# A change to a kernel

A Trainium2 kernel in Tile for eight cores. Each change is traced through the code before it is run; then its result is given, and at the end why.

## The inputs

From the reference program:

~~~python
kernel_name = 'mk_perceiver_d1_seqx_r2_49ff15'
~~~

The reference program's inputs, by name, type and shape, before any split over the cores:

~~~text
x: bfloat16 [1, 512, 512]
ctx_768: bfloat16 [1, 8192, 384]
L0_xattn_Wq: bfloat16 [512, 1024]
L0_xattn_Wk: bfloat16 [384, 1024]
L0_xattn_Wv: bfloat16 [384, 1024]
L0_xattn_Wo: bfloat16 [1024, 512]
L0_xattn_bo: bfloat16 [512]
L0_attn_Wq: bfloat16 [512, 512]
L0_attn_Wk: bfloat16 [512, 512]
L0_attn_Wv: bfloat16 [512, 512]
L0_attn_Wo: bfloat16 [512, 512]
L0_ffn_router_w: bfloat16 [512, 8]
L0_ffn_w_in: bfloat16 [8, 512, 512]
L0_ffn_b_in: bfloat16 [8, 512]
L0_ffn_w_out: bfloat16 [8, 512, 512]
L0_ffn_b_out: bfloat16 [8, 512]
~~~

## The kernel

This version passes the check below. Lines that stand in the diff are not repeated here, as marked.

~~~python
import math
import ml_dtypes
import numpy as np
import concourse.bass as bass
import concourse.tile as tile
from concourse import mybir
BF = mybir.dt.bfloat16
F32 = mybir.dt.float32
ACT = mybir.ActivationFunctionType
ALU = mybir.AluOpType
GROUPS = [list(range(8))]
NC = 8
EPS = 1e-5
BIG = 3.0e38
def input_shard_spec():
    ax = ("core_a", "core_b", "hbm")
    return {
        "x": (None, ax, None),
        "ctx_768": (None, ax, None),
        "L0_attn_Wq": (ax, None),
        "L0_attn_Wk": (ax, None),
        "L0_attn_Wv": (ax, None),
        "L0_attn_Wo": (ax, None),
    }
def _tables():
    bf = ml_dtypes.bfloat16
    cst = np.zeros((128, 272), np.float32)
    cst[:, 0:128] = np.eye(128)
    for r in range(8):
        for xx in range(16):
            cst[16 * r + xx, 128 + xx] = 1.0
    cst[:, 144:272] = 1.0
    inv = (1.0 / 10000.0 ** (np.arange(0, 32, 2, dtype=np.float32) / np.float32(32))).astype(np.float32)
    pos = np.arange(512, dtype=np.float32)
    fr = np.outer(pos, inv).astype(np.float32)
    cos, sin = np.cos(fr), np.sin(fr)
    rope = np.zeros((8, 128, 4, 64), np.float32)
    sc = -1.0 / math.sqrt(32.0)
    for d in range(128):
        j = d % 32
        f = j % 16
        sg = -1.0 if j < 16 else 1.0
        for r in range(8):
            p = slice(64 * r, 64 * r + 64)
            rope[r, d, 0] = cos[p, f]
            rope[r, d, 1] = sg * sin[p, f]
            rope[r, d, 2] = cos[p, f] * sc
            rope[r, d, 3] = sg * sin[p, f] * sc
    mask = np.zeros((8, 128, 4, 8, 16), np.float32)
    t, r, xx = np.meshgrid(np.arange(4), np.arange(8), np.arange(16), indexing="ij")
    tok = 64 * r + 16 * t + xx
    for c in range(8):
        for i in range(128):
            mask[c, i] = np.where(tok > 64 * c + i % 64, BIG, 0.0)
    return cst.astype(bf), rope.reshape(8, 128, 256), mask.reshape(8, 128, 512).astype(bf)
class Kernel:
    def __init__(self, tc, ins, outs):
        self.tc, self.nc, self.ins, self.outs = tc, tc.nc, ins, outs
    def load(self):
        nc, sp, ins = self.nc, self.sp, self.ins
        cst, rope, mask = _tables()
# ... lines 62 to 163 stand in the diff
            (recv,) = cc.sems
            inc = cc.remote_dma_broadcast_einops(dst, src, remote_sem=recv, **kw)
# ... lines 166 to 172 stand in the diff
        for g in range(2):
            for c in range(4):
                o = (4 * g + c) * 128
                nc.tensor.transpose(ps[:, o : o + 128], self.aw[:, g, 128 * c : 128 * c + 128], self.ident)
        nc.vector.tensor_copy(wt[:, 0].rearrange("p c o -> p (c o)"), ps[:, 0:512])
        nc.vector.tensor_copy(wt[:, 2].rearrange("p c o -> p (c o)"), ps[:, 512:1024])
        sv = wt[:, 0].rearrange("p c (h u j) -> p (c h) u j", u=2, j=16)
# ... lines 180 to 197 stand in the diff
        nc = self.nc
# ... lines 199 to 341 stand in the diff
        self.x2 = sp.tile([64, 512], F32, tag="xb", name="x2")
# ... lines 343 to 352 stand in the diff
        nc.vector.tensor_scalar(nm[:], top[:, 0:1], -1.0, None, ALU.mult)
        ex = sp.tile([64, 8], F32, name="ex")
        es = sp.tile([64, 1], F32, name="es")
        nc.scalar.activation(out=ex[:], in_=lg[0:64, 0:8], func=ACT.Exp, bias=nm[:], accum_out=es[:])
        mk = sp.tile([64, 8], F32, name="mk")
        nc.vector.scalar_tensor_tensor(out=mk[:], in0=lg[0:64, 0:8], scalar=top[:, 1:2], in1=ex[:], op0=ALU.is_ge, op1=ALU.mult)
        er = sp.tile([64, 1], F32, name="er")
# ... lines 360 to 391 stand in the diff
                e = 2 * b + u
# ... lines 393 to 405 stand in the diff
            self.load()
# ... lines 407 to 413 stand in the diff
def kernel(tc: tile.TileContext, ins: dict, outs: list) -> None:
    Kernel(tc, ins, outs).run()
~~~

## The check

Each version is built for the chip and then run in the instruction-level simulator with its race detector on. The run must end, and the outputs must be finite and agree with the reference within bounds. A version can fail by a data race, a semaphore race, a deadlock, NaN or inf, wrong values, a read of memory that it has not written, or a refusal by the build. The simulator fills memory that was never written with NaN and refuses most reads of bytes that still belong to an earlier tile. Tile gives a tile its slot at its first write; tiles of one tag take their slots in the order in which the code first writes them, while other ready work may be reordered; a deadlock over slots is found when the kernel is built.

## Change 1, to the kernel above

~~~diff
--- before.py
+++ after.py
@@ -62,102 +62,141 @@
         cst_d = nc.inline_tensor(cst, name="cst_tab")
         rope_d = nc.inline_tensor(rope, name="rope_tab")
         mask_d = nc.inline_tensor(mask, name="mask_tab")
-        S = nc.sync
+        S, A = nc.sync, nc.scalar
+        pid = nc.sync.partition_id()
         self.x0 = sp.tile([64, 512], BF, name="x0")
         S.dma_start(out=self.x0[:], in_=ins["x"][0])
         self.cst = sp.tile([128, 272], BF, name="cst")
-        nc.scalar.dma_start(out=self.cst[:], in_=cst_d[:, :])
+        A.dma_start(out=self.cst[:], in_=cst_d[:, :])
         self.ctx = [sp.tile([128, 4, 384], BF, tag="cx", name=f"ctx{i}", bufs=2) for i in range(2)]
         cv = ins["ctx_768"][0].rearrange("(k p) c -> p k c", p=128)
-        for i in range(2):
-            S.dma_start(out=self.ctx[i][:], in_=cv[:, 4 * i : 4 * i + 4, :])
+        wqv = ins["L0_xattn_Wq"][:, :].rearrange("(c p) n -> p c n", p=128)
+        wkv = ins["L0_xattn_Wk"][:, :].rearrange("(c p) n -> p c n", p=128)
+        wvv = ins["L0_xattn_Wv"][:, :].rearrange("(c p) n -> p c n", p=128)
         self.wq = sp.tile([128, 4, 1024], BF, tag="wq", name="wq")
-        nc.scalar.dma_start(out=self.wq[:], in_=ins["L0_xattn_Wq"][:, :].rearrange("(c p) n -> p c n", p=128))
-        self.wk = sp.tile([128, 3, 1024], BF, name="wk")
-        S.dma_start(out=self.wk[:], in_=ins["L0_xattn_Wk"][:, :].rearrange("(c p) n -> p c n", p=128))
-        self.wv = sp.tile([128, 3, 1024], BF, name="wv")
-        S.dma_start(out=self.wv[:], in_=ins["L0_xattn_Wv"][:, :].rearrange("(c p) n -> p c n", p=128))
+        self.wk = [sp.tile([128, 3, n], BF, name=f"wk{n}") for n in (256, 768)]
+        self.wv = [sp.tile([128, 3, n], BF, name=f"wv{n}") for n in (256, 768)]
+        S.dma_start(out=self.ctx[0][:], in_=cv[:, 0:4, :])
+        A.dma_start(out=self.wk[0][:], in_=wkv[:, :, 0:256])
+        S.dma_start(out=self.ctx[1][:], in_=cv[:, 4:8, :])
+        A.dma_start(out=self.wq[:, :, 0:512], in_=wqv[:, :, 0:512])
+        S.dma_start(out=self.wv[0][:], in_=wvv[:, :, 0:256])
+        A.dma_start(out=self.wq[:, :, 512:1024], in_=wqv[:, :, 512:1024])
+        S.dma_start(out=self.wk[1][:], in_=wkv[:, :, 256:1024])
+        S.dma_start(out=self.wv[1][:], in_=wvv[:, :, 256:1024])
         self.aw = sp.tile([128, 2, 512], BF, name="aw")
         for k, n in enumerate(("Wq", "Wk", "Wv", "Wo")):
             S.dma_start(out=self.aw[64 * (k % 2) : 64 * (k % 2) + 64, k // 2, :], in_=ins[f"L0_attn_{n}"][:, :])
-        self.bo = sp.tile([64, 512], BF, name="bo")
+        self.bo = sp.tile([64, 512], BF, tag="xn", name="bo")
         S.dma_start(out=self.bo[:], in_=ins["L0_xattn_bo"][:].unsqueeze(0).to_broadcast([64, 512]))
-        self.wo = sp.tile([128, 8, 512], BF, name="wo")
-        S.dma_start(out=self.wo[:], in_=ins["L0_xattn_Wo"][:, :].rearrange("(c p) n -> p c n", p=128))
-        pid = nc.sync.partition_id()
         self.rope = sp.tile([128, 4, 64], F32, name="rope")
         S.dma_start(out=self.rope[:].rearrange("p a b -> p (a b)"), in_=rope_d[bass.ds(pid, 1), :, :].rearrange("o p f -> (o p) f"))
         self.mask = sp.tile([128, 512], BF, name="mask")
         S.dma_start(out=self.mask[:], in_=mask_d[bass.ds(pid, 1), :, :].rearrange("o p f -> (o p) f"))
-        self.wr = sp.tile([128, 4, 8], BF, name="wr")
-        S.dma_start(out=self.wr[:], in_=ins["L0_ffn_router_w"][:, :].rearrange("(c p) n -> p c n", p=128))
-        self.bin = sp.tile([8, 512], BF, name="bin")
-        S.dma_start(out=self.bin[:], in_=ins["L0_ffn_b_in"][:, :])
-        self.bout = sp.tile([8, 512], BF, name="bout")
-        S.dma_start(out=self.bout[:], in_=ins["L0_ffn_b_out"][:, :])
-        self.win, self.wout = [], []
-        for e in range(8):
-            w = sp.tile([128, 4, 512], BF, name=f"win{e}")
-            S.dma_start(out=w[:], in_=ins["L0_ffn_w_in"][e].rearrange("(c p) n -> p c n", p=128))
-            self.win.append(w)
-        for e in range(8):
-            w = sp.tile([128, 4, 512], BF, name=f"wout{e}")
-            S.dma_start(out=w[:], in_=ins["L0_ffn_w_out"][e].rearrange("(c p) n -> p c n", p=128))
-            self.wout.append(w)
+        self.wrb = sp.tile([128, 4, 8], BF, name="wrb")
+        S.dma_start(out=self.wrb[:], in_=ins["L0_ffn_router_w"][:, :].rearrange("(c p) n -> p c n", p=128))
+        self.bin = sp.tile([128, 512], BF, name="bin")
+        nc.gpsimd.memset(self.bin[:], 0.0)
+        S.dma_start(out=self.bin[0:8, :], in_=ins["L0_ffn_b_in"][:, :])
+        self.bout = sp.tile([128, 512], BF, name="bout")
+        nc.gpsimd.memset(self.bout[:], 0.0)
+        S.dma_start(out=self.bout[0:8, :], in_=ins["L0_ffn_b_out"][:, :])
+        self.wo = sp.tile([128, 8, 512], BF, name="wo")
+        self.win = [sp.tile([128, 4, 512], BF, name=f"win{e}") for e in range(8)]
+        self.wout = [sp.tile([128, 4, 512], BF, name=f"wout{e}") for e in range(6)]
+        wov = ins["L0_xattn_Wo"][:, :].rearrange("(c p) n -> p c n", p=128)
+        self.bulk = [(self.wo[:, 0:4, :], wov[:, 0:4, :]), (self.wo[:, 4:8, :], wov[:, 4:8, :])]
+        self.bulk += [(self.win[e][:], ins["L0_ffn_w_in"][e].rearrange("(c p) n -> p c n", p=128)) for e in range(8)]
+        self.bulk += [(self.wout[e][:], ins["L0_ffn_w_out"][e].rearrange("(c p) n -> p c n", p=128)) for e in range(6)]
         self.ident = self.cst[:, 0:128]
         self.sel = self.cst[:, 128:144]
-        self.ones = self.cst[:, 144:272]
         self.mhalf = sp.tile([128, 1], F32, name="mhalf")
         nc.gpsimd.memset(self.mhalf[:], -0.5)
+        self.id32 = sp.tile([64, 64], F32, name="id32")
+        nc.gpsimd.tensor_copy(self.id32[:], self.cst[0:64, 0:64])
+        self.wr = sp.tile([128, 4, 8], F32, name="wr")
+        nc.gpsimd.tensor_copy(self.wr[:], self.wrb[:])
+    def late_weights(self):
+        w = self.sp.tile([128, 2, 4, 512], BF, tag="wq", name="wout67")
+        for e in (6, 7):
+            self.wout.append(w[:, e - 6])
+            self.bulk.append((w[:, e - 6], self.ins["L0_ffn_w_out"][e].rearrange("(c p) n -> p c n", p=128)))
+    def load_bulk(self, behind):
+        if not self.bulk:
+            return
+        dst, src = self.bulk.pop(0)
+        d = self.nc.sync.dma_start(out=dst, in_=src)
+        self.after(d, behind)
+    def after(self, late, early):
+        self.tc.add_manual_dep(late.ins, early.ins.name, mybir.DependencyInfo(mybir.DependencyClass.Sync, mybir.DependencyReason.DATA), reason="paced load")
+    def wcol(self, w, c, j):
+        return w[0][:, c, 128 * j : 128 * j + 128] if j < 2 else w[1][:, c, 128 * j - 256 : 128 * j - 128]
     def kvbank(self, dt=F32):
-        return self.pp.tile([128, 512 if dt is F32 else 1024], dt, tag="kv", name="kvb", bufs=2)
+        return self.pp.tile([128, 512 if dt is F32 else 1024], dt, tag="kv", name="kvb", bufs=1)
     def sbank(self):
-        return self.pp.tile([128, 2, 512], F32, tag="s", name="sb", bufs=2)
-    def obank(self, a):
-        return self.pp.tile([128, 512], F32, tag=f"o{a}", name=f"ob{a}", bufs=1)
-    def layernorm(self, src, tag):
+        return self.pp.tile([128, 2, 512], F32, tag="s", name="sb", bufs=3)
+    def obank(self):
+        return self.pp.tile([128, 512], F32, tag="o", name="ob", bufs=1)
+    def warm(self, n, cols=512):
+        if n:
+            d = self.sbank()
+            for _ in range(n):
+                self.nc.tensor.matmul(d[:, 0, 0:cols], lhsT=self.wo[:, 0, 0:128], rhs=self.wo[:, 1, 0:cols], start=True, stop=True)
+    def layernorm(self, src, tag, fp32=False, bank=None, fill=0):
         nc, sp = self.nc, self.sp
         st = sp.tile([64, 6], F32, name=f"st{tag}")
         nc.vector.bn_stats(out=st[:], in_=src)
         mv = sp.tile([64, 2], F32, name=f"mv{tag}")
         nc.vector.bn_aggr(out=mv[:], in_=st[:])
         ve = sp.tile([64, 1], F32, name=f"ve{tag}")
-        nc.gpsimd.tensor_scalar(ve[:], mv[:, 1:2], EPS, None, ALU.add)
+        nc.vector.tensor_scalar(ve[:], mv[:, 1:2], EPS, None, ALU.add)
         rs = sp.tile([64, 1], F32, name=f"rs{tag}")
         nc.gpsimd.tensor_tensor(rs[:], ve[:], self.mhalf[0:64, :], op=ALU.pow)
-        xn = sp.tile([64, 512], BF, tag="xn", name="xn")
+        dt = F32 if fp32 else BF
+        xn = sp.tile([64, 512], dt, tag="xf" if fp32 else "xn", name=f"xn{tag}")
         nc.vector.tensor_scalar(xn[:], src, mv[:, 0:1], rs[:], ALU.subtract, ALU.mult)
-        ps = self.kvbank(BF)
+        if fill:
+            self.warm(fill)
+        ps = self.kvbank(dt)
+        ident = self.id32[:] if fp32 else self.ident[0:64, 0:64]
         for c in range(4):
-            nc.tensor.transpose(ps[:, 64 * c : 64 * c + 64], xn[:, 128 * c : 128 * c + 128], self.ident[0:64, 0:64])
+            nc.tensor.transpose(ps[:, 64 * c : 64 * c + 64], xn[:, 128 * c : 128 * c + 128], ident)
         xt = sp.tile([128, 4, 64], BF, name=f"xt{tag}")
         nc.vector.tensor_copy(xt[:].rearrange("p c t -> p (c t)"), ps[:, 0:256])
-        return xt
+        if not fp32:
+            return xt
+        x32 = sp.tile([128, 4, 64], F32, name=f"x32{tag}")
+        nc.scalar.copy(x32[:].rearrange("p c t -> p (c t)"), ps[:, 0:256])
+        return xt, x32
     def front(self):
         nc, sp = self.nc, self.sp
-        xt = self.layernorm(self.x0[:], "a")
-        ps = self.kvbank()
-        for d in range(8):
-            for c in range(4):
-                nc.tensor.matmul(ps[:, 64 * d : 64 * d + 64], lhsT=self.wq[:, c, 128 * d : 128 * d + 128], rhs=xt[:, c, :], start=c == 0, stop=c == 3)
-        qm = sp.tile([128, 512], BF, name="qm")
-        nc.vector.tensor_copy(qm[:], ps[:])
-        self.qall = sp.tile([128, 8, 512], BF, name="qall")
-        self.allgather(self.qall[:], qm[:])
         self.xb = sp.tile([64, 512], F32, tag="xb", name="xb")
         nc.gpsimd.tensor_tensor(self.xb[:], self.x0[:], self.bo[:], op=ALU.add)
+        xt = self.layernorm(self.x0[:], "a")
+        self.qall = []
+        ps = self.sbank()
+        for h in range(2):
+            for d in range(4):
+                for c in range(4):
+                    nc.tensor.matmul(ps[:, h, 64 * d : 64 * d + 64], lhsT=self.wq[:, c, 512 * h + 128 * d : 512 * h + 128 * d + 128], rhs=xt[:, c, :], start=c == 0, stop=c == 3)
+            qm = sp.tile([128, 256], BF, name=f"qm{h}")
+            nc.vector.tensor_copy(qm[:], ps[:, h, 0:256])
+            qa = sp.tile([128, 8, 256], BF, name=f"qall{h}")
+            self.allgather(qa[:], qm[:])
+            self.qall.append(qa)
     def ctx_transpose(self):
         nc, sp = self.nc, self.sp
         self.ctxT = [sp.tile([128, 3, 512], BF, name=f"ctxT{i}") for i in range(2)]
         for i in range(2):
+            ps = self.sbank()[:].rearrange("p a n -> p (a n)").bitcast(BF)
             for c in range(3):
-                ps = self.kvbank(BF)
                 for k in range(4):
-                    nc.tensor.transpose(ps[:, 128 * k : 128 * k + 128], self.ctx[i][:, k, 128 * c : 128 * c + 128], self.ident)
+                    o = 512 * c + 128 * k
+                    nc.tensor.transpose(ps[:, o : o + 128], self.ctx[i][:, k, 128 * c : 128 * c + 128], self.ident)
                 if c % 2 == 0:
-                    nc.vector.tensor_copy(self.ctxT[i][:, c, :], ps[:, 0:512])
+                    nc.vector.tensor_copy(self.ctxT[i][:, c, :], ps[:, 512 * c : 512 * c + 512])
                 else:
-                    nc.scalar.copy(self.ctxT[i][:, c, :], ps[:, 0:512])
+                    nc.scalar.copy(self.ctxT[i][:, c, :], ps[:, 512 * c : 512 * c + 512])
     def exchange(self, dst, src, **kw):
         tc = self.tc
         with tc.collective(replica_groups=GROUPS, shared_outs=[dst], sems=1) as cc:
@@ -166,7 +205,7 @@
             cc.wait_inc(recv, inc, acquire=[dst])
     def allgather(self, dst, src):
         self.exchange(dst, src, repeat="R p f -> S p R f")
-    def weights_exchange(self):
+    def weights_exchange(self, cc):
         nc, sp = self.nc, self.sp
         wt = sp.tile([128, 3, 4, 128], BF, name="wt")
         ps = self.kvbank(BF)
@@ -180,18 +219,16 @@
         dv = wt[:, 1].rearrange("p c (h u j) -> p (c h) u j", u=2, j=16)
         nc.gpsimd.tensor_copy(dv[:, :, 0, :], sv[:, :, 1, :])
         nc.gpsimd.tensor_copy(dv[:, :, 1, :], sv[:, :, 0, :])
-        self.wt = sp.tile([128, 3, 4, 2, 512], BF, name="wtall")
         dv = self.wt[:].rearrange("p g c w (r o) -> p (g c w) r o", r=8)
         sv = wt[:].rearrange("p g c (w o) -> p (g c w) o", w=2)
-        with self.tc.collective(replica_groups=GROUPS, shared_outs=[self.wt[:]], sems=2) as cc:
-            for h in range(2):
-                inc = cc.remote_dma_broadcast_einops(dv[:, 12 * h : 12 * h + 12], sv[:, 12 * h : 12 * h + 12], remote_sem=cc.sems[h], repeat="R p m o -> S p m R o")
-                cc.wait_inc(cc.sems[h], inc, acquire=[self.wt[:]])
+        for h in range(2):
+            inc = cc.remote_dma_broadcast_einops(dv[:, 12 * h : 12 * h + 12], sv[:, 12 * h : 12 * h + 12], remote_sem=cc.sems[8 + h], repeat="R p m o -> S p m R o")
+            cc.wait_inc(cc.sems[8 + h], inc, acquire=[self.wt[:]])
     def proj_k(self, j, i):
         nc = self.nc
         ps = self.kvbank()
         for c in range(3):
-            nc.tensor.matmul(ps[:], lhsT=self.wk[:, c, 128 * j : 128 * j + 128], rhs=self.ctxT[i][:, c, :], start=c == 0, stop=c == 2)
+            nc.tensor.matmul(ps[:], lhsT=self.wcol(self.wk, c, j), rhs=self.ctxT[i][:, c, :], start=c == 0, stop=c == 2)
         self.KT[j, i] = self.sp.tile([128, 512], BF, tag=f"KT{i}", name=f"KT{i}", bufs=2)
         nc.vector.tensor_copy(self.KT[j, i][:], ps[:])
     def proj_v(self, j, i):
@@ -199,143 +236,197 @@
         ps = self.kvbank()
         for k in range(4):
             for c in range(3):
-                nc.tensor.matmul(ps[:, 128 * k : 128 * k + 128], lhsT=self.ctxT[i][:, c, 128 * k : 128 * k + 128], rhs=self.wv[:, c, 128 * j : 128 * j + 128], start=c == 0, stop=c == 2)
+                nc.tensor.matmul(ps[:, 128 * k : 128 * k + 128], lhsT=self.ctxT[i][:, c, 128 * k : 128 * k + 128], rhs=self.wcol(self.wv, c, j), start=c == 0, stop=c == 2)
         self.V[j, i] = self.sp.tile([128, 4, 2, 65], BF, tag=f"V{i}", name=f"V{i}", bufs=2)
         nc.gpsimd.memset(self.V[j, i][:, :, :, 64:65], 1.0)
         nc.vector.tensor_copy(self.V[j, i][:, :, :, 0:64], ps[:].rearrange("p (k a d) -> p k a d", k=4, a=2))
     def alloc_kv(self):
-        nc, sp = self.nc, self.sp
+        sp = self.sp
         self.KT, self.V = {}, {}
-        self.recv = [sp.tile([128, 4, 130], BF, name=f"recv{j}") for j in range(8)]
+        self.recv = [sp.tile([128, 4, 256], BF, name=f"recv{j}") for j in range(8)]
+        self.wt = sp.tile([128, 3, 4, 2, 512], BF, tag="wt", name="wtall")
         self.OT = [sp.tile([128, 64], BF, name=f"OT{j}") for j in range(8)]
-        self.rinv = sp.tile([128, 8, 64], F32, name="rinv")
-    def scores(self, j, k):
-        nc = self.nc
+    def qk(self, u):
+        nc = self.nc
+        j, hq, kp = u // 8, (u // 4) % 2, u % 4
         s = self.sbank()
-        for a in range(2):
-            p = slice(64 * a, 64 * a + 64)
-            q = self.qall[p, :, 64 * j : 64 * j + 64].rearrange("p r (t x) -> p t r x", t=4)
-            nc.tensor.matmul(s[:, a, :], lhsT=self.KT[j, k // 4][p, 128 * (k % 4) : 128 * (k % 4) + 128], rhs=q, start=True, stop=True)
-        P = self.sp.tile([128, 2, 512], BF, tag="P", name="P", bufs=3)
-        nc.scalar.activation(out=P[:], in_=s[:], func=ACT.Exp, scale=0.125)
-        return P
-    def pv(self, j, k, P, O):
-        nc = self.nc
-        for a in range(2):
+        for i in range(2):
+            k = 2 * kp + i
+            for a in range(2):
+                p = slice(64 * a, 64 * a + 64)
+                q = self.qall[j // 4][p, :, 64 * (j % 4) + 32 * hq : 64 * (j % 4) + 32 * hq + 32].rearrange("p r (t x) -> p t r x", t=2)
+                nc.tensor.matmul(s[:, a, 256 * i : 256 * i + 256], lhsT=self.KT[j, k // 4][p, 128 * (k % 4) : 128 * (k % 4) + 128], rhs=q, start=True, stop=True)
+        P = self.sp.tile([128, 2, 512], BF, tag="P", name="P", bufs=4)
+        self.exps[u] = nc.scalar.activation(out=P[:], in_=s[:], func=ACT.Exp, scale=0.125)
+        self.P[u] = P
+    def pv(self, u, cc):
+        nc = self.nc
+        j, hq, kp = u // 8, (u // 4) % 2, u % 4
+        if kp == 0:
+            self.O = self.obank()
+        P, O = self.P.pop(u), self.O
+        for i in range(2):
+            k = 2 * kp + i
+            for a in range(2):
+                for t in range(2):
+                    o = 65 * (2 * t + a)
+                    nc.tensor.matmul(O[:, o : o + 65], lhsT=P[:, a, 256 * i + 128 * t : 256 * i + 128 * t + 128], rhs=self.V[j, k // 4][:, k % 4, a, :], start=(k == 0 and a == 0 and t == 0), stop=(k == 7), skip_group_check=True)
+        if kp == 3:
+            if hq == 0:
+                self.osb = self.sp.tile([128, 4, 4, 64], BF, tag="osb", name="osb", bufs=2)
+            osb = self.osb
+            ov = O[:, 0:260].rearrange("p (t a f) -> p t a f", t=2, a=2)
+            nc.vector.tensor_copy(osb[:, 2 * hq : 2 * hq + 2, 0:2, :], ov[:, :, :, 0:64])
+            nc.vector.tensor_copy(osb[:, 2 * hq : 2 * hq + 2, 2:4, :], ov[:, :, :, 64:65].to_broadcast([128, 2, 2, 64]))
+            if hq == 1:
+                inc = cc.remote_dma_broadcast_einops(self.recv[j][:], osb[:].rearrange("p t a f -> p t (a f)"), remote_sem=cc.sems[j], rearrange="R (S p) t f -> S (R p) t f")
+                cc.wait_inc(cc.sems[j], inc, acquire=[self.recv[j][:]])
+    def combine(self, j):
+        nc = self.nc
+        ps = self.kvbank()
+        r = self.recv[j]
+        for g in (1, 0):
             for t in range(4):
-                nc.tensor.matmul(O[a][:, 65 * t : 65 * t + 65], lhsT=P[:, a, 128 * t : 128 * t + 128], rhs=self.V[j, k // 4][:, k % 4, a, :], start=(k == 0 and t == 0), stop=(k == 7), skip_group_check=True)
-    def send_o(self, j, O, cc):
-        nc = self.nc
-        osb = self.sp.tile([128, 4, 130], BF, tag="osb", name="osb", bufs=3)
-        for a in range(2):
-            nc.vector.tensor_copy(osb[:, :, 64 * a : 64 * a + 64], O[a][:, 0:260].rearrange("p (t f) -> p t f", t=4)[:, :, 0:64])
-            nc.vector.tensor_copy(osb[:, :, 128 + a : 129 + a], O[a][:, 0:260].rearrange("p (t f) -> p t f", t=4)[:, :, 64:65])
-        inc = cc.remote_dma_broadcast_einops(self.recv[j][:], osb[:], remote_sem=cc.sems[j], rearrange="R (S p) t f -> S (R p) t f")
-        cc.wait_inc(cc.sems[j], inc, acquire=[self.recv[j][:]])
-    def combine(self, j):
-        nc = self.nc
-        ps = self.kvbank()
-        r = self.recv[j][:]
-        for t in range(4):
-            for a in range(2):
-                nc.tensor.matmul(ps[64 * a : 64 * a + 64, 64 + 16 * t : 80 + 16 * t], lhsT=r[:, t, 128 + a : 129 + a].to_broadcast([128, 64]), rhs=self.sel, start=True, stop=True)
-        for t in range(4):
-            nc.tensor.matmul(ps[:, 16 * t : 16 * t + 16], lhsT=r[:, t, 0:128], rhs=self.sel, start=True, stop=True)
-        nc.vector.reciprocal(self.rinv[:, j, :], ps[:, 64:128])
-        nc.vector.tensor_tensor(self.OT[j][:], ps[:, 0:64], self.rinv[:, j, :], op=ALU.mult)
+                nc.tensor.matmul(ps[:, 64 * g + 16 * t : 64 * g + 16 * t + 16], lhsT=r[:, t, 128 * g : 128 * g + 128], rhs=self.sel, start=True, stop=True)
+        rinv = self.sp.tile([128, 64], F32, tag="rinv", name="rinv", bufs=2)
+        if True:
+            cb = self.sp.tile([128, 128], F32, tag="comb", name="comb", bufs=2)
+            nc.vector.tensor_copy(cb[:], ps[:, 0:128])
+            nc.vector.reciprocal(rinv[:], cb[:, 64:128])
+            nc.vector.tensor_tensor(self.OT[j][:], cb[:, 0:64], rinv[:], op=ALU.mult)
     def cross(self):
         nc, tc = self.nc, self.tc
+        self.exps, self.P = {}, {}
         for i in range(2):
             self.proj_k(0, i)
+        for i in range(2):
             self.proj_v(0, i)
-        with tc.collective(replica_groups=GROUPS, shared_outs=[r[:] for r in self.recv], sems=8) as cc:
-            prev = None
-            for j in range(8):
-                O = [self.obank(a) for a in range(2)]
-                for k in range(8):
-                    P = self.scores(j, k)
-                    if prev is not None:
-                        self.pv(*prev)
-                        if prev[1] == 7:
-                            self.send_o(prev[0], prev[3], cc)
-                    prev = (j, k, P, O)
-                    if j < 7 and k in (1, 2, 3, 4):
-                        (self.proj_k if k < 3 else self.proj_v)(j + 1, (k + 1) % 2)
-                    if j > 0 and k == 6:
+        with tc.collective(replica_groups=GROUPS, shared_outs=[r[:] for r in self.recv] + [self.wt[:]], sems=10) as cc:
+            with tc.manual_schedule(engines={mybir.EngineType.PE}):
+                self.qk(0)
+                for s in range(32):
+                    j, r = s // 4, s % 4
+                    for u in (2 * s + 1, 2 * s + 2):
+                        if u < 64:
+                            self.qk(u)
+                    if r == 2 and j > 0:
                         self.combine(j - 1)
-                if j == 7:
-                    self.wops = self.kvbank()
-                    for m in range(7):
-                        self.wo_mm(m)
-            self.pv(*prev)
-            self.send_o(prev[0], prev[3], cc)
-        self.combine(7)
+                    if s > 0:
+                        self.pv(2 * s - 1, cc)
+                    if j < 7:
+                        (self.proj_k if r < 2 else self.proj_v)(j + 1, r % 2)
+                    elif r == 3:
+                        self.wops = self.kvbank()
+                        for m in range(7):
+                            self.wo_mm(m)
+                    self.pv(2 * s, cc)
+                    if s == 5:
+                        self.weights_exchange(cc)
+                    if s >= 2:
+                        self.load_bulk(self.exps[2 * s])
+                self.pv(63, cc)
+        self.combine7()
+    def combine7(self):
+        nc = self.nc
+        ps = self.obank()
+        r = self.recv[7]
+        for g in (1, 0):
+            for t in range(4):
+                nc.tensor.matmul(ps[:, 64 * g + 16 * t : 64 * g + 16 * t + 16], lhsT=r[:, t, 128 * g : 128 * g + 128], rhs=self.sel, start=True, stop=True)
+        rinv = self.sp.tile([128, 64], F32, tag="rinv", name="rinv", bufs=2)
+        nc.vector.reciprocal(rinv[:], ps[:, 64:128])
+        nc.vector.tensor_tensor(self.OT[7][:], ps[:, 0:64], rinv[:], op=ALU.mult)
         self.wo_mm(7)
         self.x1 = self.sp.tile([64, 512], F32, tag="x1", name="x1")
         nc.vector.tensor_tensor(self.x1[:], self.wops[0:64, :], self.xb[:], op=ALU.add)
     def wo_mm(self, m):
         self.nc.tensor.matmul(self.wops[0:64, :], lhsT=self.OT[m][:], rhs=self.wo[:, m, :], start=m == 0, stop=m == 7)
     def self_attn(self):
-        nc, sp = self.nc, self.sp
-        xt = self.layernorm(self.x1[:], "b")
+        nc, sp, tc = self.nc, self.sp, self.tc
+        xt = self.layernorm(self.x1[:], "b", fill=8)
         wt = self.wt
         qk = sp.tile([128, 2, 4, 64], BF, name="qk")
-        for u in (1, 0):
-            ps = self.kvbank()
+        kall = sp.tile([128, 8, 256], BF, tag="cx", name="kall", bufs=2)
+        vall = sp.tile([128, 4, 512], BF, tag="cx", name="vall", bufs=2)
+        def proj(u):
+            s = self.sbank()
+            t = sp.tile([128, 2, 4, 64], F32, tag="rt", name="rt")
             for g in range(2):
                 for d in range(4):
                     for c in range(4):
-                        nc.tensor.matmul(ps[:, 256 * g + 64 * d : 256 * g + 64 * d + 64], lhsT=wt[:, g, c, u, 128 * d : 128 * d + 128], rhs=xt[:, c, :], start=c == 0, stop=c == 3)
-            t = sp.tile([128, 2, 4, 64], F32, tag="rt", name="rt")
-            for g in range(2):
+                        nc.tensor.matmul(s[:, g, 64 * d : 64 * d + 64], lhsT=wt[:, g, c, u, 128 * d : 128 * d + 128], rhs=xt[:, c, :], start=c == 0, stop=c == 3)
                 tab = self.rope[:, (2 if u == 0 else 0) + g, :].unsqueeze(1).to_broadcast([128, 4, 64])
-                nc.vector.tensor_tensor(t[:, g], ps[:, 256 * g : 256 * g + 256].rearrange("p (c i) -> p c i", c=4), tab, op=ALU.mult)
+                nc.vector.tensor_tensor(t[:, g], s[:, g, 0:256].rearrange("p (c i) -> p c i", c=4), tab, op=ALU.mult)
             nc.vector.tensor_tensor(qk[:, u], t[:, 0], t[:, 1], op=ALU.add)
-            if u == 1:
-                kall = sp.tile([128, 8, 256], BF, tag="cx", name="kall", bufs=2)
-                self.allgather(kall[:], qk[:, 1].rearrange("p c i -> p (c i)"))
+        proj(1)
+        self.allgather(kall[:], qk[:, 1].rearrange("p c i -> p (c i)"))
         ps = self.kvbank()
         for c in range(4):
             nc.tensor.matmul(ps[0:64, :], lhsT=xt[:, c, :], rhs=wt[:, 2, c, 0, :], start=c == 0, stop=c == 3)
         vs = sp.tile([64, 512], BF, name="vs")
         nc.scalar.copy(vs[:], ps[0:64, :])
-        vall = sp.tile([128, 4, 512], BF, tag="cx", name="vall", bufs=2)
         self.exchange(vall[:], vs[:], repeat="R (t x) f -> S (R x) t f", sizes={"t": 4})
-        OT, OL = self.obank(0), self.obank(1)
-        n = 0
-        for a in range(4):
-            s = self.sbank()
+        proj(0)
+        OT = self.obank()
+        L = sp.tile([128, 8], F32, name="L")
+        S, PT = {}, {}
+        def score(a):
+            S[a] = s = self.sbank()
             p = slice(32 * a, 32 * a + 32)
             for cc in range(2):
                 for u in range(2):
                     c = 2 * cc + u
                     kk = kall[p, :, 64 * c : 64 * c + 64].rearrange("p r (t x) -> p t r x", t=4)
                     nc.tensor.matmul(s[64 * u : 64 * u + 64, cc, :], lhsT=qk[p, 0, c, :], rhs=kk, start=True, stop=True)
-            for cc in range(2):
-                m = sp.tile([128, 1], F32, tag="am", name="am", bufs=4)
-                nc.vector.tensor_tensor_reduce(out=s[:, cc, :], in0=s[:, cc, :], in1=self.mask[:], scale=1.0, scalar=BIG, op0=ALU.add, op1=ALU.min, accum_out=m[:])
-                P = sp.tile([128, 512], BF, tag="AP", name="AP", bufs=3)
-                nc.scalar.activation(out=P[:], in_=s[:, cc, :], func=ACT.Exp, scale=-1.0, bias=m[:])
-                pt = self.kvbank(BF)
+        def soft(n):
+            a, cc = n // 2, n % 2
+            s = S[a]
+            m = sp.tile([128, 1], F32, tag="am", name="am", bufs=4)
+            nc.vector.tensor_tensor_reduce(out=s[:, cc, :], in0=s[:, cc, :], in1=self.mask[:], scale=1.0, scalar=BIG, op0=ALU.add, op1=ALU.min, accum_out=m[:])
+            P = sp.tile([128, 512], BF, tag="P", name="AP", bufs=4)
+            nc.scalar.activation(out=P[:], in_=s[:, cc, :], func=ACT.Exp, scale=-1.0, bias=m[:], accum_out=L[:, n : n + 1])
+            r = sp.tile([128, 1], F32, tag="ar", name="ar", bufs=4)
+            nc.vector.reciprocal(r[:], L[:, n : n + 1])
+            P2 = sp.tile([128, 512], BF, tag="AP2", name="AP2", bufs=2)
+            nc.vector.tensor_scalar(P2[:], P[:], r[:], None, ALU.mult)
+            pt = s[:, cc, :].bitcast(BF)
+            for t in range(4):
+                nc.tensor.transpose(pt[:, 128 * t : 128 * t + 128], P2[:, 128 * t : 128 * t + 128], self.ident)
+            PT[n] = sp.tile([128, 512], BF, tag="APT", name="APT", bufs=3)
+            if n % 2:
+                nc.vector.tensor_copy(PT[n][:], pt[:, 0:512])
+            else:
+                nc.scalar.copy(PT[n][:], pt[:, 0:512])
+        def pv(n):
+            a, cc = n // 2, n % 2
+            p = slice(32 * a, 32 * a + 32)
+            for u in range(2):
+                c = 2 * cc + u
+                h = 4 * c + a
                 for t in range(4):
-                    nc.tensor.transpose(pt[:, 128 * t : 128 * t + 128], P[:, 128 * t : 128 * t + 128], self.ident)
-                PT = sp.tile([128, 4, 128], BF, tag="PT", name="PT", bufs=3)
-                if n % 2:
-                    nc.vector.tensor_copy(PT[:].rearrange("p t q -> p (t q)"), pt[:, 0:512])
-                else:
-                    nc.scalar.copy(PT[:].rearrange("p t q -> p (t q)"), pt[:, 0:512])
-                n += 1
-                for u in range(2):
-                    c = 2 * cc + u
-                    h = 4 * c + a
-                    for t in range(4):
-                        nc.tensor.matmul(OT[p, 64 * c : 64 * c + 64], lhsT=vall[:, t, 32 * h : 32 * h + 32], rhs=PT[:, t, 64 * u : 64 * u + 64], start=t == 0, stop=t == 3)
-                    for t in range(4):
-                        nc.tensor.matmul(OL[p, 64 * c : 64 * c + 64], lhsT=self.ones[:, 0:32], rhs=PT[:, t, 64 * u : 64 * u + 64], start=t == 0, stop=t == 3)
-        rl = sp.tile([128, 256], F32, name="rl")
-        nc.vector.reciprocal(rl[:], OL[:, 0:256])
+                    nc.tensor.matmul(OT[p, 64 * c : 64 * c + 64], lhsT=vall[:, t, 32 * h : 32 * h + 32], rhs=PT[n][:, 128 * t + 64 * u : 128 * t + 64 * u + 64], start=t == 0, stop=t == 3)
+        with tc.manual_schedule(engines={mybir.EngineType.PE}):
+            for a in range(3):
+                score(a)
+            soft(0)
+            soft(1)
+            score(3)
+            soft(2)
+            soft(3)
+            pv(0)
+            pv(1)
+            soft(4)
+            soft(5)
+            pv(2)
+            pv(3)
+            soft(6)
+            soft(7)
+            pv(4)
+            pv(5)
+            pv(6)
+            pv(7)
         on = sp.tile([128, 4, 64], BF, name="on")
-        nc.vector.tensor_tensor(on[:].rearrange("p c i -> p (c i)"), OT[:, 0:256], rl[:], op=ALU.mult)
+        nc.vector.tensor_copy(on[:].rearrange("p c i -> p (c i)"), OT[:, 0:256])
         ps = self.kvbank()
         for c in range(4):
             nc.tensor.matmul(ps[0:64, :], lhsT=on[:, c, :], rhs=wt[:, 2, c, 1, :], start=c == 0, stop=c == 3)
@@ -343,10 +434,13 @@
         nc.vector.tensor_tensor(self.x2[:], ps[0:64, :], self.x1[:], op=ALU.add)
     def moe(self):
         nc, sp = self.nc, self.sp
-        xt = self.layernorm(self.x2[:], "c")
+        xt, x32 = self.layernorm(self.x2[:], "c", fp32=True, fill=8)
+        H = []
+        for b in range(2):
+            H.append(self.expert_in(b, xt))
         lg = self.kvbank()
         for c in range(4):
-            nc.tensor.matmul(lg[0:64, 0:8], lhsT=xt[:, c, :], rhs=self.wr[:, c, :], start=c == 0, stop=c == 3)
+            nc.tensor.matmul(lg[0:64, 0:8], lhsT=x32[:, c, :], rhs=self.wr[:, c, :], start=c == 0, stop=c == 3)
         top = sp.tile([64, 8], F32, name="top")
         nc.vector.max(out=top[:], in_=lg[0:64, 0:8])
         nm = sp.tile([64, 1], F32, name="nm")
@@ -360,32 +454,20 @@
         nc.vector.reciprocal(er[:], es[:])
         gate = sp.tile([64, 8], BF, name="gate")
         nc.vector.tensor_scalar(gate[:], mk[:], er[:], None, ALU.mult)
-        G = self.kvbank()
+        G = self.obank()
         for e in range(8):
             nc.tensor.matmul(G[:, 64 * e : 64 * e + 64], lhsT=gate[:, e : e + 1].to_broadcast([64, 128]), rhs=self.ident[0:64, 0:64], start=True, stop=True)
         Gs = sp.tile([128, 8, 64], BF, name="Gs")
         nc.vector.tensor_copy(Gs[:].rearrange("p e i -> p (e i)"), G[:])
         gt = self.kvbank()
         nc.tensor.matmul(gt[0:8, 0:64], lhsT=gate[:], rhs=self.ident[0:64, 0:64], start=True, stop=True)
-        gts = sp.tile([8, 64], BF, name="gts")
-        nc.vector.tensor_copy(gts[:], gt[0:8, 0:64])
-        Y = self.obank(0)
-        hgs = []
-        for b in range(4):
-            H = self.sbank()
-            for u in range(2):
-                e = 2 * b + u
-                for d in range(4):
-                    o = H[:, 0, 256 * u + 64 * d : 256 * u + 64 * d + 64]
-                    nc.tensor.matmul(o, lhsT=self.bin[:, 128 * d : 128 * d + 128], rhs=self.ident[0:8, e : e + 1].to_broadcast([8, 64]), start=True, stop=False)
-                    for c in range(4):
-                        nc.tensor.matmul(o, lhsT=self.win[e][:, c, 128 * d : 128 * d + 128], rhs=xt[:, c, :], start=False, stop=c == 3)
-            hg = sp.tile([128, 2, 4, 64], BF, tag="hg", name="hg", bufs=2)
-            nc.scalar.activation(out=hg[:].rearrange("p e d i -> p (e d i)"), in_=H[:, 0, :], func=ACT.Gelu_apprx_tanh)
-            hh = sp.tile([128, 2, 4, 64], BF, name=f"hh{b}")
-            for u in range(2):
-                nc.vector.tensor_tensor(hh[:, u], hg[:, u], Gs[:, 2 * b + u, :].unsqueeze(1).to_broadcast([128, 4, 64]), op=ALU.mult)
-            hgs.append(hh)
+        gts = sp.tile([128, 64], BF, name="gts")
+        nc.gpsimd.memset(gts[:], 0.0)
+        nc.vector.tensor_copy(gts[0:8, :], gt[0:8, 0:64])
+        hgs = [self.expert_act(0, H[0], Gs), self.expert_act(1, H[1], Gs)]
+        for b in (2, 3):
+            hgs.append(self.expert_act(b, self.expert_in(b, xt), Gs))
+        Y = self.obank()
         nc.tensor.matmul(Y[0:64, :], lhsT=gts[:], rhs=self.bout[:], start=True, stop=False)
         for b in range(4):
             for u in range(2):
@@ -393,13 +475,32 @@
                 for d in range(4):
                     h = d % 2
                     nc.tensor.matmul(Y[64 * h : 64 * h + 64, :], lhsT=hgs[b][:, u, d, :], rhs=self.wout[e][:, d, :], start=(h == 1 and e == 0 and d == 1), stop=(e == 7 and d >= 2))
+        ob = sp.tile([64, 512], BF, name="ob")
         t1 = sp.tile([64, 512], F32, tag="x1", name="t1")
         nc.vector.tensor_tensor(t1[:], Y[0:64, :], self.x2[:], op=ALU.add)
-        ob = sp.tile([64, 512], BF, name="ob")
         nc.vector.tensor_tensor(ob[:], Y[64:128, :], t1[:], op=ALU.add)
-        oall = sp.tile([64, 8, 512], BF, tag="wq", name="oall")
+        oall = sp.tile([64, 8, 512], BF, tag="wt", name="oall")
         self.allgather(oall[:], ob[:])
         nc.sync.dma_start(out=self.outs[0][0].rearrange("(r p) f -> p r f", r=8), in_=oall[:])
+    def expert_in(self, b, xt):
+        nc = self.nc
+        H = self.sbank()
+        for u in range(2):
+            e = 2 * b + u
+            for d in range(4):
+                o = H[:, 0, 256 * u + 64 * d : 256 * u + 64 * d + 64]
+                nc.tensor.matmul(o, lhsT=self.bin[:, 128 * d : 128 * d + 128], rhs=self.ident[:, e : e + 1].to_broadcast([128, 64]), start=True, stop=False)
+                for c in range(4):
+                    nc.tensor.matmul(o, lhsT=self.win[e][:, c, 128 * d : 128 * d + 128], rhs=xt[:, c, :], start=False, stop=c == 3)
+        return H
+    def expert_act(self, b, H, Gs):
+        nc, sp = self.nc, self.sp
+        hg = sp.tile([128, 2, 4, 64], BF, tag="hg", name="hg", bufs=2)
+        nc.scalar.activation(out=hg[:].rearrange("p e d i -> p (e d i)"), in_=H[:, 0, :], func=ACT.Gelu_apprx_tanh)
+        hh = sp.tile([128, 2, 4, 64], BF, tag="P", name="hh", bufs=4)
+        for u in range(2):
+            nc.vector.tensor_tensor(hh[:, u], hg[:, u], Gs[:, 2 * b + u, :].unsqueeze(1).to_broadcast([128, 4, 64]), op=ALU.mult)
+        return hh
     def run(self):
         tc = self.tc
         with tc.sbuf_pool(name="sb", bufs=1) as self.sp, tc.psum_pool(name="ps", bufs=1) as self.pp:
@@ -407,7 +508,7 @@
             self.alloc_kv()
             self.front()
             self.ctx_transpose()
-            self.weights_exchange()
+            self.late_weights()
             self.cross()
             self.self_attn()
             self.moe()
~~~

### Trace

1. Hunks in order.
 - load: two DMA queues; wk and wv split; bo moves to tag "xn"; bin and bout padded to 128 rows; wo, win and wout queued in `self.bulk`; id32 and fp32 wr added.
 - late_weights, load_bulk, after: wout 6 and 7 in tag "wq", with paced DMAs.
 - Banks: kv 1 buffer, s 3, o 1; warm; layernorm gains an fp32 form.
 - front: q in two halves. ctx_transpose: moved to sbank.
 - weights_exchange: moves inside the cross collective, sems 8 and 9. Its output `self.wt` is allocated in alloc_kv with tag "wt".
 - qk, pv, combine, cross: units 0..63, PE order fixed.
 - self_attn: manual PE order, P normalised, transposes written into score banks.
 - moe: expert_in and expert_act; oall in tag "wt".

2. PSUM. kv is 1 bank, s is 2 banks × 3 = 6, and o is 1. The sum is 8 banks, which is exactly what there is. The fp32 transposes fill 256 of 512 columns of a kv bank, so they fit.

3. Load. Does `xn` in layernorm "a" overwrite bo too early? `self.xb` is emitted first and reads bo; the slot passes on only after that read. bin and bout are memset over 128 rows and then loaded in rows 0:8, so `ident[:, e:e+1]` multiplies only written rows and picks row e. id32 and wr are copied from loaded tiles. Closed.

4. Bulk. There are 2 + 8 + 6 + 2 = 18 entries, and `if s >= 2` gives 30 calls, so the list empties at s=19. `self.exps[2 * s]` exists, because qk(2s) was emitted at s-1 (qk(0) before the loop). wout67 needs the wq slot; front reads wq last and is emitted before it. Both are 8192 bytes per partition. wo arrives at s=2 and 3, while its first reader is at s=31. Closed.

5. Cross, first trips. s=0: qk(1), qk(2), proj_k(1,0), pv(0). s=1: qk(3), qk(4), pv(1), proj_k(1,1), pv(2). Before pv(2s-1) the live P tiles are 2s-1 to 2s+2, which is four for `bufs=4`; P of 2s+2 takes the slot of 2s-2, whose pv precedes it on PE. Score banks are freed by exps.

6. Cross, middle. At s=4j, proj_k(j+1,0) takes the slot of KT[j-1], whose last reader qk(8j-1) was at s=4j-1. proj_v(j+1,·) at s=4j+2 takes V[j-1], last read by pv(8j-1) at s=4j. qk(8j+8) comes at s=4j+3, after both K projections. Closed.

7. Cross, end. At s=31 wops takes the kv bank after combine(6) at s=30. pv(62) and pv(63) finish O, and combine7 takes the o bank after the osb copies. No second kv bank is wanted while wops lives. Closed.

8. Written bits in pv: only k=0, a=0, t=0 has start. The other three column groups of 65 find their bits clear, overwrite, then accumulate. The Trainium skill's PSUM page allows `first_mm` on only the first matmul in a bank with disjoint columns. In qk the two row halves a=0 and a=1 write different banks, so no two row tiles meet in one bank.

9. Layout. osb columns 0:128 hold two heads and 128:256 their denominators, each repeated 64 times. combine's g=1 puts denominators in ps 64:128 and g=0 numerators in 0:64. The t index 2·hq+t agrees with the slice 32·hq. Closed.

10. Weights exchange at s=5. Which tiles carry tag "wt"? alloc_kv writes `self.wt = sp.tile([128, 3, 4, 2, 512], BF, tag="wt", name="wtall")`. The kept line in weights_exchange is `wt = sp.tile([128, 3, 4, 128], BF, name="wt")`, with no tag. An untagged tile takes its name as tag: the earlier `w = sp.tile(..., name=f"win{e}")` tiles are all live at once in a pool of `bufs=1`, so a given name, not the variable, separates them. Here name and variable are both `wt`, so either reading gives tag "wt". In the earlier version wtall had no tag and stood under its own name, so the two never met.

11. With `bufs=1` there is one slot for the local wt, wtall and oall. The local wt is written first by `nc.vector.tensor_copy(wt[:, 0]...)`. Its last readers are the broadcasts, whose source `sv` is the local wt and whose destination `dv` is `self.wt`. The first write of wtall therefore needs the slot of a tile that this very operation still reads. The release waits for the broadcast, and the broadcast waits for the release.

12. Could the other order rescue it? If `shared_outs=[... self.wt[:]]` gives wtall its slot when the collective opens, local wt must wait for wtall's release. That release follows the self_attn matmuls reading `wt[:, g, c, u, ...]`, whose data comes from local wt. That is a cycle too.

13. Space, bytes per partition, smalls aside. Load tiles, with cx at 2×4096, about 103400; recv 16384; wt slot 24576; OT 1024; P 8192; osb 4096; rinv, comb and qm 2560; qall 8192; ctxT 6144; KT 4096; V 4160; xb, x1 and xf 6144; xt and x32 2560; qk, rt and vs 4096; AP2, APT and on 5632; Gs, gts, hg and ob 4224. The sum is about 205500, plus some hundreds of small bytes. The limit is about 212992, and a separate local wt (3072) would fit as well.

14. self_attn. score(3) needs S[0], freed by the PT copies of soft(0) and soft(1), emitted before it. APT has 3 slots: the copy of PT3 waits for pv(0), which on PE follows only soft(3)'s transposes, and those do not need PT3. Transposes into `s[:, cc, :].bitcast(BF)` follow the exp read. Closed.

15. moe. H[0] and H[1] hold two of three s buffers; lg, then gt, share kv in order; G is copied out before Y takes o. The hh tiles are four in tag P of four. Closed.

16. Weighing. Arithmetic, banks and the unit pipeline close. The one fault is the tag "wt" shared by the local source and the gathered destination, certain on every schedule if the default tag is the name. The forecast is a slot deadlock found at the build; the remaining doubt is the default-tag rule itself.

Verdict before the run: it deadlocks (chance of passing: 27 in 100).

### Result

The version deadlocked.

~~~text
concourse.bass_interp.DeadlockException: Deadlock detected!
Tile V0_838 (needed by I-839, InstMemset from kernel.py::241) is waiting for a slot of tag 'V0' (without tag= or offset=, a tile's tag is its name) of pool 'sb' (bufs=2); all of that tag's slots are held by V0_438, V0_647.
Tile V1_886 (needed by I-887, InstMemset from kernel.py::241) is waiting for a slot of tag 'V1' (without tag= or offset=, a tile's tag is its name) of pool 'sb' (bufs=2); all of that tag's slots are held by V1_486, V1_695.
Tile wt_576 (needed by I-586, InstTensorCopy from kernel.py::216) is waiting for a slot of tag 'wt' (without tag= or offset=, a tile's tag is its name) of pool 'sb' (bufs=1); all of that tag's slots are held by wtall_169.
Tile kvb_609 (needed by I-610, InstMatmult from kernel.py::290) is waiting for a slot of tag 'kv' of pool 'ps' (bufs=1); all of that tag's slots are held by kvb_577.
If the tiles on a line above must be live at the same time, raise bufs= for their tag or give some of them another tag.
Core 0, ins I-587, InstTensorCopy from kernel.py::217 deadlocked waiting for instruction I-586, InstTensorCopy from kernel.py::216 to start in instruction I-587
Core 0, ins I-588, InstTensorCopy from kernel.py::220 deadlocked waiting for instruction I-586, InstTensorCopy from kernel.py::216 to complete in instruction I-588
Core 0, ins I-589, InstTensorCopy from kernel.py::221 deadlocked waiting for instruction I-586, InstTensorCopy from kernel.py::216 to complete in instruction I-589
Core 0, ins I-590, InstRemoteDMABroadcastHostgenTriggerAnt from kernel.py::225 deadlocked waiting for instruction I-589, InstTensorCopy from kernel.py::221 to complete in instruction I-590
Core 0, ins I-590, InstRemoteDMABroadcastHostgenTriggerAnt from kernel.py::225 deadlocked waiting for instruction I-586, InstTensorCopy from kernel.py::216 to complete in instruction I-590
[cut]
~~~

## Trying a fix

Steps 10 to 12 found this fault. Tile wt_576 wants the only slot of tag 'wt', held by wtall_169, whose gathered data comes from wt_576; kvb_609, V0_838 and V1_886 wait downstream. The local source needs a tag of its own.

~~~diff
--- before.py
+++ after.py
@@ -208,5 +208,5 @@
     def weights_exchange(self, cc):
         nc, sp = self.nc, self.sp
-        wt = sp.tile([128, 3, 4, 128], BF, name="wt")
+        wt = sp.tile([128, 3, 4, 128], BF, tag="wloc", name="wloc")
         ps = self.kvbank(BF)
         for g in range(2):
~~~

The local source gets a slot that nothing else uses, so its copies can run, free kvb_577 and let the PE order reach combine(0) and the later pv units. The two V waits then end as well. The cost is 3072 bytes per partition on about 206500, below about 212,800. What remains is a fault that the deadlock hid: a race in the merged collective, a paced load, or values in the rewritten attention. The printed slot orders all close. Chance of passing: 80 in 100.

The patched version passed the check.

The run confirms that a tag of its own for the local source cures the fault; the patched version was not run on a chip. It adds no ordering and costs 3072 bytes per partition. Renaming the tag `"wt"` of `wtall` and `oall` would serve too. The cause cites "Steps 10 to 12", but step 12 alone gives the order that occurred: `wtall_169` held the slot, while step 11 has the local tile written first.

## Why change 1 failed

Rule, from the message: "without tag= or offset=, a tile's tag is its name". A tile without `tag=` therefore shares slots with any tile of its pool tagged with that name; under `bufs=1` the one that the code first writes later waits for the other's last access, which here depends on the waiting tile's data. Before the change both tiles went by their own names, `wt` and `wtall`, and that protected the kept line.

On a chip. The build stops while the instructions are being ordered, so no program exists and nothing reaches a chip.

The trace in hindsight. Steps 10 and 12 decided it: the untagged local `wt` meets `tag="wt"`, and with `wtall` in the slot, "That is a cycle too".

Step 11 is false in "The local wt is written first": in the message the local tile is the one that waits. Its cycle, the destination waiting for its source's release, is not the one that occurred.

The recount upholds 8 banks, 18 bulk entries ending at s=19, four live P tiles and about 205500 bytes.

Step 10 inferred the default-tag rule and step 16 left it in doubt; the message settles it. The pass of the patched version supports the space sum and steps 14 and 15 in the simulator. No second fault showed.

To carry over. When a change gives a tile an explicit tag, compare it with the names of all untagged tiles in that pool, since a name is the default tag. With `bufs=1`, a broadcast's source and its destination must not share a tag.
